# A change to a kernel

A Trainium2 kernel in raw Bass. Each change is traced through the code before it is run; then its result is given, and at the end why.

## The inputs

The reference program's inputs, by name, type and shape:

~~~text
L0_attn_a_hidden_states: float32 [16, 1024, 256]
L0_attn_a_w_qkv: float32 [768, 256]
L0_attn_a_b_qkv: float32 [768]
L0_attn_b_Wq: float32 [256, 256]
L0_attn_b_Wk: float32 [256, 256]
L0_attn_b_Wv: float32 [256, 256]
L0_attn_b_Wo: float32 [256, 256]
L0_attn_b_lambda_q1: float32 [8]
L0_attn_b_lambda_k1: float32 [8]
L0_attn_b_lambda_q2: float32 [8]
L0_attn_b_lambda_k2: float32 [8]
L0_attn_b_subln_g: float32 [16]
L0_ffn_cn_w1: float32 [256, 256]
L0_ffn_cn_b1: float32 [256]
L0_ffn_cn_w2: float32 [256, 128]
L0_ffn_cn_b2: float32 [128]
L0_ffn_cn_w3: float32 [128, 64]
L0_ffn_cn_b3: float32 [64]
L0_ffn_cn_w4: float32 [64, 1]
L0_ffn_cn_b4: float32 [1]
L0_ffn_gc_w1: float32 [256, 128]
L0_ffn_gc_b1: float32 [128]
L0_ffn_gc_w2: float32 [128, 64]
L0_ffn_gc_b2: float32 [64]
L0_ffn_gc_w3: float32 [64, 1]
L0_ffn_gc_b3: float32 [1]
L0_ffn_adaptive_range: float32 [1]
~~~

## The kernel

This version passes the check below. Parts that the changes do not touch are left out, as marked.

~~~python
from contextlib import ExitStack
import concourse.bass as bass
from concourse import mybir
F32 = mybir.dt.float32
BF16 = mybir.dt.bfloat16
ALU = mybir.AluOpType
ACT = mybir.ActivationFunctionType
AX = mybir.AxisListType
P = 128
N, D = 1024, 256
T = N // P
C = D // P
HALF = 512
NB = N // HALF
EPS = 1e-5
LB = 32
LH = 16
LD = D // LH
LC = LH // C
RB = N // LD
DH = 32
DD = 8
DP = DD // 2
VH = DH // 2
VW = 32
G = 4
PS = 3
NG = DH // G
# ... lines 29 to 35 left out
PB = 2
TT = PB * T
CH = PB * NB
LAMBDA_INIT = 0.8 - 0.6 * 2.718281828459045 ** (-0.3 * 12)
def build(nc, a, out, scratch, rows):
    B = a["x"].shape[0]
    PAIRS = B // PB
    with ExitStack() as ctx:
# ... lines 44 to 46 left out
        def sem(name):
            s = ctx.enter_context(nc.semaphore(name))
            sems.append(s)
            return s
        ps = ctx.enter_context(nc.psum_tensor("ps", [P, 8, HALF], F32))
        x = sb("x", [P, TT, D])
        hh = sb("hh", [P, 8 * N])
# ... lines 54 to 84 left out
        hmask = sb("hmask", [P, LC])
        sign = sb("sign", [P, C])
        st = sb("st", [P, TT, 6])
        mv = sb("mv", [P, TT, 2])
        rstd = sb("rstd", [P, TT])
        nhalf = sb("nhalf", [P, TT])
# ... lines 91 to 93 left out
        k7 = sb("k7", [P, 1])
# ... lines 95 to 97 left out
        work = sb("work", [P, 17408])
# ... lines 99 to 105 left out
        xin = vbuf[:, 4 * N:8 * N].rearrange("p (t d) -> p t d", t=TT)
# ... lines 107 to 112 left out
        s_c = sem("s_c")
# ... lines 114 to 129 left out
            def _(sp):
                sp.dma_start(xin[:, :, :], tokens(a["x"], 0, 0, TT)).then_inc(s_x0, 16)
                for dst, src in loads:
                    full = tuple(slice(None) for _ in src.shape)
                    sp.dma_start(dst[full], src).then_inc(s_w, 16)
                sp.wait_ge(s_w, 16 * len(loads))
                sp.wait_ge(s_x0, 16)
            @block.gpsimd
            def _(pool):
                pool.memset(nhalf[:, :], -0.5).then_inc(s_c, 1)
                pool.memset(none[:, :], -1.0).then_inc(s_c, 1)
                pool.wait_ge(s_c, 2)
# ... lines 142 to 145 left out
                def link(ins):
                    done[0] += 1
                    ins.then_inc(s_v0, 1)
                    v.wait_ge(s_v0, done[0])
# ... lines 150 to 167 left out
            def _(act):
                act.wait_ge(s_v0, 16)
                act.activation(lt[:, 2:4], lt[:, 0:2], ACT.Exp).then_inc(s_lam, 1)
        s_v1 = sem("s_v1")
        with nc.Block() as block:
            @block.vector
            def _(v):
                v.wait_ge(s_lam, 1)
                v.tensor_tensor(lt[:, 4:5], lt[:, 3:4], lt[:, 2:3], ALU.subtract).then_inc(s_v1, 1)
                v.wait_ge(s_v1, 1)
                v.tensor_scalar(nlam[:, :], lt[:, 4:5], -LAMBDA_INIT, None, ALU.add).then_inc(s_v1, 1)
# ... lines 179 to 191 stand in the diff
                    def normalised(n):
                        for t in range(4 * n, 4 * n + 4):
                            v.tensor_scalar(h[:, t, :], x[:, t, :], mv[:, t, 0:1], rstd[:, t:t + 1],
                                            ALU.subtract, ALU.mult).then_inc(s_h, 1)
                    def keep(n):
# ... lines 197 to 216 stand in the diff
                        pe.wait_ge(s_h, t + 1)
                        for c in range(C):
                            at = (t % 4) * P
                            mm = pe.transpose(ps[:, 4 * (t // T) + c * NB + t % T // 4, at:at + P],
                                              h[:, t, c * P:(c + 1) * P], ident[:, :])
                        mm.then_inc(s_tp, 1)
                @block.scalar
                def _(act):
                    for n in range(CH):
# ... lines 226 to 238 stand in the diff
            mx, zs, rz = (work[:, o + i * TT * LH:o + (i + 1) * TT * LH].rearrange("p (t h) -> p t h", t=TT)
                          for i in range(3))
            s_qk = sem("la_qk")
            s_qke = sem("la_qke")
            s_val = sem("la_val")
            s_z = sem("la_z")
            s_vz = sem("la_vz")
# ... lines 246 to 252 stand in the diff
            BLK = P // LB
            REGROUP = T + 3
            def qk_bank(b, k):
                return KV[k] * NB if b == 0 else VB + 2 * (k % 2)
            with nc.Block() as block:
                @block.tensor
                def _(pe):
# ... lines 260 to 271 left out
                    def v_piece(b, r):
                        pe.wait_ge(s_qke, (len(KV) + 3 if b else 1) + r // 2)
                        for t in (2 * r, 2 * r + 1):
                            for c in range(C):
                                mm = pe.matmul(ps[:, VB + r, (t % 2) * D:(t % 2 + 1) * D],
                                               hT[:, b, c, t * P:(t + 1) * P],
                                               w_qkv[:, c, 2 * D:3 * D], start=c == 0, stop=c == C - 1)
                        mm.then_inc(s_val, 1)
                    def scores(t):
                        b, tb = t // T, t % T
                        if tb == 0:
# ... lines 283 to 302 stand in the diff
                            for e in range(2):
# ... lines 304 to 310 stand in the diff
                    def regroup(b, k):
                        if k == 0:
                            pe.wait_ge(s_x, T * (b + 1))
                        if b == 0:
                            pe.wait_ge(s_vz, VR + k + 1)
# ... lines 316 to 326 left out
                    for r in range(VR):
                        v_piece(0, r)
                    for t in range(TT + 2):
                        if t < TT:
                            scores(t)
                        if t >= 2:
# ... lines 333 to 372 stand in the diff
                        return ps[:, t % 2, :].rearrange("p (h n) -> p h n", h=LH)
                    def maximum(t):
                        v.wait_ge(s_sc, C * (t + 1))
                        v.tensor_reduce(mx[:, t, :], scores_of(t), AX.X, ALU.max).then_inc(s_mx, 1)
                    def shift(t):
                        v.wait_ge(s_mx, t + 1)
# ... lines 379 to 392 left out
                    def residual(b, k):
                        c, i0 = k // 2, (k % 2) * 8
                        v.wait_ge(s_rg, 4 * b + k + 1)
                        xv, xi = (y[:, T * b + 4 * c:T * b + 4 * c + 4, i0 * LD:(i0 + 8) * LD]
                                  .rearrange("p h (i d) -> p h i d", d=LD) for y in (x, xin))
                        v.tensor_tensor(xv, xi, ps[:, VB + k, :].rearrange("p (i h d) -> p h i d", i=8, d=LD),
                                        ALU.add).then_inc(s_xs, 1)
                        if k % 2:
                            v.wait_ge(s_xs, 4 * b + k + 1)
                            for t in range(T * b + 4 * c, T * b + 4 * c + 4):
                                v.bn_stats(st[:, t, :], x[:, t, :])
                    for r in range(VR):
                        v_keep(0, r)
                    for t in range(TT + 1):
                        if t >= 1:
                            total(t - 1)
                        if t < TT:
                            maximum(t)
                        if t >= 1:
                            inverse(t - 1)
                        if t < TT:
# ... lines 414 to 423 stand in the diff
                def _(act):
                    def qk_keep(b, k):
                        m = KV[k]
                        act.wait_ge(s_qk, len(KV) * b + k + 1)
                        src = ps[:, qk_bank(b, k):qk_bank(b, k) + NB, :].rearrange("p b n -> p (b n)")
                        act.activation(qkT[:, b, m, :], src, ACT.Identity, bias=b_qk[:, m:m + 1]).then_inc(s_qke, 1)
                    def exponentials(t):
                        act.wait_ge(s_sd, t + 1)
                        if t >= 2:
                            act.wait_ge(s_pa, BLK * (t - 1))
                        act.activation(pr[t % 2], sd[t % 2], ACT.Exp, scale=LD ** -0.5).then_inc(s_pr, 1)
                    def place(t):
                        act.wait_ge(s_tr, t + 1)
# ... lines 437 to 443 stand in the diff
                    def keep(t):
                        b, tb = t // T, t % T
                        act.wait_ge(s_o, t + 1)
                        act.copy(hT[:, b, :, tb * P:(tb + 1) * P],
                                 ps[:, 2 + t % 2, 0:D].rearrange("p (c n) -> p c n", c=C)).then_inc(s_x, 1)
                    for k in range(len(KV)):
                        qk_keep(0, k)
                    for t in range(TT + 3):
                        if t < TT:
                            exponentials(t)
                        if 1 <= t <= TT:
                            place(t - 1)
                        if t >= 3:
# ... lines 457 to 467 stand in the diff
            tmp = [hT[:, chunk_of(n)[0], :, chunk_of(n)[1]] for n in range(CH)]
            sm = work[:, 16 * N:17 * N]
            gm = sm[:, 0:2 * PB].rearrange("p (c b) -> p c b", c=C)
            ga, gb, gt, gk, base = sm[:, 4:6], sm[0:64, 6:8], sm[:, 8:10], sm[:, 10:12], sm[:, 12:14]
# ... lines 472 to 475 left out
            s_l1, s_eu, s_ev = sem(f"{tag}_l1"), sem(f"{tag}_eu"), sem(f"{tag}_ev")
            s_gm, s_g, s_ga, s_bs = sem(f"{tag}_gm"), sem(f"{tag}_g"), sem(f"{tag}_ga"), sem(f"{tag}_bs")
            s_a1, s_l2, s_a2 = sem(f"{tag}_a1"), sem(f"{tag}_l2"), sem(f"{tag}_a2")
            s_l3, s_a3, s_l4, s_th = sem(f"{tag}_l3"), sem(f"{tag}_a3"), sem(f"{tag}_l4"), sem(f"{tag}_th")
            s_cr, s_rw = sem(f"{tag}_cr"), sem(f"{tag}_rw")
# ... lines 481 to 489 stand in the diff
                    def global_net(layer):
                        if layer == 0:
                            pe.wait_ge(s_gm, PB)
                            for c in range(C):
                                mm = pe.matmul(ps[:, 7, 0:2], g1[:, c, :], gm[:, c, :], start=c == 0,
                                               stop=c == C - 1)
                            mm.then_inc(s_g, 1)
                        elif layer == 1:
                            pe.wait_ge(s_ga, 1)
                            pe.matmul(ps[0:64, 7, 2:4], g2[:, :], ga, start=True, stop=True).then_inc(s_g, 1)
                        else:
                            pe.wait_ge(s_ga, 2)
                            pe.matmul(ps[:, 7, 4:6], g3r[:, :], gb, start=True, stop=True).then_inc(s_g, 1)
                    def layer1(n):
# ... lines 504 to 533 stand in the diff
                            for t in range(4):
# ... lines 535 to 553 stand in the diff
                        act.wait_ge(s_g, 1)
                        act.activation(ga, ps[:, 7, 0:2], ACT.Gelu, bias=c1[:, 0:1], scale=1.0 / N).then_inc(s_ga, 1)
                        act.wait_ge(s_g, 2)
                        act.activation(gb, ps[0:64, 7, 2:4], ACT.Gelu, bias=c2[:, 0:1]).then_inc(s_ga, 1)
                        act.wait_ge(s_g, 3)
# ... lines 559 to 582 stand in the diff
                    def last(group):
                        for n in group:
# ... lines 585 to 615 stand in the diff
                    def link(ins):
                        done[0] += 1
                        ins.then_inc(s_v, 1)
                        v.wait_ge(s_v, done[0])
# ... lines 620 to 633 stand in the diff
                        ck1, ck2, ck3 = (ck[:, b, i, :] for i in range(CYCLES))
                        v.wait_ge(s_ck[b], 16 * (CYCLES - 1))
                        link(v.tensor_tensor(f1[b], ck1, ck2, ALU.mult))
                        link(v.tensor_scalar(f2[b], f1[b], -1.0, 1.0, ALU.mult, ALU.add))
                        link(v.tensor_tensor(f3[b], ck1, ck2, ALU.add))
                        v.wait_ge(s_tz, NB * (b + 1))
# ... lines 640 to 647 left out
                        v.wait_ge(s_f, b + 1)
                    def blocks(y, t):
                        return y[:, t, :].rearrange("p (k q) -> p k q", k=4)
                    def add_twisted(b, t):
                        tt = T * b + t
                        hk, xk = blocks(h, tt), blocks(x, tt)
                        v.scalar_tensor_tensor(out=xk[:, 0:4:3, :], in0=hk[:, 2:0:-1, :], scalar=f7[b][:, t:t + 1],
# ... lines 655 to 721 stand in the diff
                            sp.dma_start(ck[:, b, i, :], rows[i, b, :].rearrange("(t p) -> p t", p=P),
# ... lines 723 to 730 stand in the diff
                    for b in range(PB):
                        sp.wait_ge(s_ck[b], 16 * (CYCLES - 1))
        def diff_project():
            UNITS = PB * 2
            room = [[work[:, (6 * i + k) * N:(6 * i + k + 1) * N] for k in range(6)] for i in range(2)]
# ... lines 736 to 841 left out
        s_tp, s_rz, s_nm, s_at, s_sq = (sem(f"do_{n}") for n in ("tp", "rz", "nm", "at", "sq"))
# ... lines 843 to 908 left out
        def diff_attention(project_pe, project_values, project_dve, project_pool, project_act, project_sp,
# ... lines 910 to 928 left out
            EB, OB = (4, 5, 6), 7
# ... lines 930 to 960 left out
            with nc.Block() as block:
# ... lines 962 to 1066 left out
                def _(v):
                    def reduce(m):
                        g, t, i, r = max_tile(m)
                        b = max_bank(m)
                        if m % STEPS == 0 and g >= 2:
                            v.wait_ge(s_mc, CUTS * (g - 1))
                        v.wait_ge(s_ms, NB * (m + 1))
                        v.tensor_reduce(mfull[:, g % 2, r // ROWS, i * T + t:i * T + t + 1],
                                        ps[:, b:b + NB, :].rearrange("p b n -> p (b n)"), AX.X,
                                        ALU.max).then_inc(s_mr, 1)
                    project_dve(v)
                    for m in range(LAST):
                        reduce(m)
                    for step in (combine, mean_square, normalise):
                        for j in range(2):
                            step(v, j)
# ... lines 1083 to 1086 left out
                        def link(ins):
                            done[0] += 1
                            ins.then_inc(s_mc, 1)
                            pool.wait_ge(s_mc, done[0])
# ... lines 1091 to 1100 left out
                        def link(ins):
                            done[0] += 1
                            ins.then_inc(s_ch, 1)
                            pool.wait_ge(s_ch, done[0])
# ... lines 1105 to 1128 left out
                def _(act):
# ... lines 1130 to 1154 left out
                    for e in CLOCK:
                        if e in EARLY:
                            keep_raw(EARLY.index(e))
                        if 0 <= e < LAST:
                            for n in range(NB):
                                exponentials(NB * e + n)
                        if at(e, TURN) is not None:
# ... lines 1162 to 1168 stand in the diff
                def _(pe):
                    def features(t):
                        if t == T:
# ... lines 1172 to 1193 left out
                @block.vector
                def _(v):
                    def residual(t):
                        v.wait_ge(s_wm, t + 1)
                        v.tensor_tensor(x[:, t, :], x[:, t, :], ps[:, 2 + t % 2, 0:D], ALU.add).then_inc(s_wx, 1)
                    def statistics(t):
                        v.wait_ge(s_wx, t + 1)
                        v.bn_stats(st[:, t, :], x[:, t, :])
                    for step in (combine, mean_square):
                        for j in (2, 3):
                            step(v, j)
                    for t in range(TT + 1):
                        if t < TT:
# ... lines 1207 to 1212 stand in the diff
                def _(pool):
# ... lines 1214 to 1219 stand in the diff
                        act.wait_ge(s_wt, t + 1)
# ... lines 1221 to 1235 stand in the diff
            nc.all_engine_barrier()
def rope_tables():
    import numpy as np
# ... lines 1239 to 1242 left out
def kernel(**inputs):
# ... lines 1244 to 1256 left out
    A, Bb, F = "L0_attn_a_", "L0_attn_b_", "L0_ffn_"
# ... lines 1258 to 1286 left out
    aps, ins = {}, {}
    for name, v in arrays.items():
        v = np.ascontiguousarray(v)
        ins["in_" + name] = v
        aps[name] = nc.dram_tensor("in_" + name, v.shape, mybir.dt.from_np(v.dtype), kind="ExternalInput").ap()
    shape = arrays["x"].shape
    out = nc.dram_tensor("out_0", shape, F32, kind="ExternalOutput").ap()
    scratch = nc.dram_tensor("scratch", (PB, 2, PARTS, 2, P, N), BF16, kind="Internal").ap()
# ... lines 1295 to 1298 left out
~~~

## The check

Each version is built for the chip and then run in the instruction-level simulator with its race detector on. The run must end, and the outputs must be finite and agree with the reference within bounds. A version can fail by a data race, a semaphore race, a deadlock, NaN or inf, wrong values, a read of memory that it has not written, or a refusal by the build. The simulator fills memory that was never written with NaN and refuses most reads of bytes that still belong to an earlier tile. The race detector takes semaphore waits and drains, with what follows from them, as order. Queue order serves between TensorE's matmuls and transposes, except in the row-tile case below; on another engine it does not order a compute instruction's write after an earlier compute instruction's read, whatever the distance. It also counts as data races, when nothing orders them, two engines on one PSUM bank and 32-partition quadrant, reads included; two matmuls from different row tiles of one tiling mode into one bank and quadrant; and two Pool instructions in which different Q7 cores both read or both write the same 16 partitions, the cores being counted from each operand's start partition. A wait on an engine's compute instruction covers its earlier compute instructions. Most reads of SBUF or PSUM bytes last written under another tensor's name are refused, padding included.

## Change 1, to the kernel above

~~~diff
--- before.py
+++ after.py
@@ -179,13 +179,34 @@
                 for t in range(TT):
                     v.bn_stats(st[:, t, :], xin[:, t, :]).then_inc(s_v1, 1)
                 v.wait_ge(s_v1, 2 + TT)
+                for t in range(TT):
+                    v.bn_aggr(mv[:, t, :], st[:, t, :]).then_inc(s_v1, 1)
+                v.wait_ge(s_v1, 2 + 2 * TT)
+                v.tensor_scalar(rstd[:, :], mv[:, :, 1], EPS, None, ALU.add).then_inc(s_v1, 1)
+            @block.gpsimd
+            def _(pool):
+                pool.wait_ge(s_v1, 3 + 2 * TT)
+                pool.tensor_tensor(rstd[:, :], rstd[:, :], nhalf[:, :], ALU.pow).then_inc(s_c, 1)
+                pool.wait_ge(s_c, 3)
             @block.sync
             def _(sp):
                 for r in (0, ROWS):
                     sp.dma_start(kop[r + KQ:r + KM, :, :, :], a["minus"]).then_inc(s_w, 16)
                 sp.wait_ge(s_w, 16 * (len(loads) + 2))
-        def layernorm(tag, x=x):
-            s_mv, s_rs, s_h, s_tp = (sem(f"{tag}_{n}") for n in ("mv", "rs", "h", "tp"))
+        def spread(v, norm, b):
+            s_mv, s_var, s_rs = norm
+            sequence = slice(T * b, T * (b + 1))
+            for t in range(T * b, T * (b + 1)):
+                v.bn_aggr(mv[:, t, :], st[:, t, :]).then_inc(s_mv, 1)
+            v.wait_ge(s_mv, T * (b + 1))
+            v.tensor_scalar(rstd[:, sequence], mv[:, sequence, 1], EPS, None, ALU.add).then_inc(s_var, 1)
+        def root(pool, norm, b):
+            s_mv, s_var, s_rs = norm
+            sequence = slice(T * b, T * (b + 1))
+            pool.wait_ge(s_var, b + 1)
+            pool.tensor_tensor(rstd[:, sequence], rstd[:, sequence], nhalf[:, sequence], ALU.pow).then_inc(s_rs, 1)
+        def layernorm(tag, norm=None, x=x):
+            s_h, s_tp = (sem(f"{tag}_{n}") for n in ("h", "tp"))
             with nc.Block() as block:
                 @block.vector
                 def _(v):
@@ -197,20 +218,19 @@
                         b, cols = chunk_of(n)
                         v.wait_ge(s_tp, 4 * (n + 1))
                         v.tensor_copy(hT[:, b, 1, cols], ps[:, 4 * b + NB + n % NB, :])
-                    for t in range(TT):
-                        v.bn_aggr(mv[:, t, :], st[:, t, :]).then_inc(s_mv, 1)
-                    v.wait_ge(s_mv, TT)
-                    v.tensor_scalar(rstd[:, :], mv[:, :, 1], EPS, None, ALU.add).then_inc(s_rs, 1)
-                    v.wait_ge(s_rs, 2)
+                    if norm:
+                        spread(v, norm, 1)
                     for n in range(CH + 1):
                         if n < CH:
+                            if norm and n % NB == 0:
+                                v.wait_ge(norm[2], n // NB + 1)
                             normalised(n)
                         if n >= 1:
                             keep(n - 1)
-                @block.gpsimd
-                def _(pool):
-                    pool.wait_ge(s_rs, 1)
-                    pool.tensor_tensor(rstd[:, :], rstd[:, :], nhalf[:, 0:TT], ALU.pow).then_inc(s_rs, 1)
+                if norm:
+                    @block.gpsimd
+                    def _(pool):
+                        root(pool, norm, 1)
                 @block.tensor
                 def _(pe):
                     for t in range(TT):
@@ -226,13 +246,16 @@
                         b, cols = chunk_of(n)
                         act.wait_ge(s_tp, 4 * (n + 1))
                         act.copy(hT[:, b, 0, cols], ps[:, 4 * b + n % NB, :])
-        def local_attention():
+        def local_attention(norm):
             qkT = work[:, 0:8 * N].rearrange("p (b m n) -> p b m n", b=PB, m=4)
-            zeroed = work[:, 8 * N:16 * N].rearrange("p (b k) -> p b k", b=PB)
-            vz = work[:, 8 * N:16 * N].rearrange("p (b t h w) -> p b t h w", b=PB, t=T, w=2 * LD)
-            vze = work[:, 8 * N:16 * N].rearrange("p (t j e s d) -> p t j e s d", t=TT, e=2, s=2, d=LD)
+            padded = work[:, 8 * N:12 * N]
+            vz = padded.rearrange("p (t h w) -> p t h w", t=T, w=2 * LD)
+            vze = padded.rearrange("p (t j e s d) -> p t j e s d", t=T, e=2, s=2, d=LD)
             PT = [low[:, 2 * N * i:2 * N * (i + 1)].rearrange("p (h n) -> p h n", h=LH) for i in range(2)]
-            kx = [hh[:, i * N:(i + 1) * N].rearrange("p (h n) -> p h n", h=LC) for i in range(4)]
+            cleared = [hh[:, 0:4 * N], work[:, 12 * N:16 * N]]
+            kx = [y.rearrange("p (c h n) -> p c h n", c=C, h=LC) for y in cleared]
+            PAIR = 2 * P
+            KXS = 16 * C * LC
             sd = [qf[:, i * HALF:(i + 1) * HALF].rearrange("p (h n) -> p h n", h=LH) for i in range(2)]
             pr = [qf[:, (2 + i) * HALF:(3 + i) * HALF].rearrange("p (h n) -> p h n", h=LH) for i in range(2)]
             o = 16 * N
@@ -246,7 +269,8 @@
             VB = 4
             KV = (2, 3, 0, 1)
             VR = T // 2
-            s_kx, s_sc, s_mx, s_sd = sem("la_kx"), sem("la_sc"), sem("la_mx"), sem("la_sd")
+            s_kx = [sem(f"la_kx{i}") for i in range(2)]
+            s_sc, s_mx, s_sd = sem("la_sc"), sem("la_mx"), sem("la_sd")
             s_pr, s_zs, s_rz, s_nm = sem("la_pr"), sem("la_zs"), sem("la_rz"), sem("la_nm")
             s_tr, s_pa, s_o, s_x = sem("la_tr"), sem("la_pa"), sem("la_o"), sem("la_x")
             s_rg, s_xs = sem("la_rg"), sem("la_xs")
@@ -283,20 +307,22 @@
                             pe.wait_ge(s_qke, len(KV) * (b + 1))
                         if t >= 2:
                             pe.wait_ge(s_sd, t - 1)
+                        pe.wait_ge(s_kx[t // 2 % 2], KXS * (t // 4 + 1))
                         for c in range(C):
-                            pe.wait_ge(s_kx, C * t + c + 1)
                             for k in range(BLK):
                                 r = slice(k * LB, (k + 1) * LB)
                                 mm = pe.matmul(ps[r, t % 2, c * 256:(c + 1) * 256],
                                                qkT[:, b, c, tb * P + k * LB:tb * P + (k + 1) * LB],
-                                               kx[(C * t + c) % len(kx)][:, :, r],
+                                               kx[t // 2 % 2][:, c, :, t % 2 * P + k * LB:t % 2 * P + (k + 1) * LB],
                                                start=True, stop=True)
                             mm.then_inc(s_sc, 1)
                     def values(t):
                         b, tb = t // T, t % T
                         pe.wait_ge(s_pa, BLK * (t + 1))
-                        if tb == 0:
-                            pe.wait_ge(s_vz, VR * (b + 1))
+                        if b == 0 and tb == 0:
+                            pe.wait_ge(s_vz, VR)
+                        if b and tb % 2 == 0:
+                            pe.wait_ge(s_vz, VR + tb // 2 + 1)
                         if t >= 2:
                             pe.wait_ge(s_x, t - 1)
                         for c in range(C):
@@ -304,7 +330,7 @@
                                 for j in range(4):
                                     i = LC * c + 2 * j + e
                                     mm = pe.matmul(ps[32 * j:32 * (j + 1), 2 + t % 2, c * P:(c + 1) * P],
-                                                   vz[:, b, tb, i, :], PT[t % 2][:, i, :], start=e == 0, stop=e == 1,
+                                                   vz[:, tb, i, :], PT[t % 2][:, i, :], start=e == 0, stop=e == 1,
                                                    skip_group_check=True)
                         mm.then_inc(s_o, 1)
                     pick = ident[:, :].rearrange("p (h e d) -> p e h d", e=2, d=LD)
@@ -333,40 +359,48 @@
                             values(t - 2)
                         if t < 4:
                             qk_piece(1, t)
-                        elif t < 8:
-                            v_piece(1, t - 4)
+                        elif t < 4 + 2 * VR and t % 2 == 0:
+                            v_piece(1, t // 2 - 2)
                         if REGROUP <= t < REGROUP + 4:
                             regroup(0, t - REGROUP)
                     for k in range(4):
                         regroup(1, k)
                 @block.gpsimd
                 def _(pool):
-                    for b in range(PB):
-                        pool.memset(zeroed[:, b, :], 0.0).then_inc(s_z, 1)
+                    pool.memset(cleared[0], 0.0).then_inc(s_z, 1)
+                    pool.memset(padded, 0.0).then_inc(s_z, 1)
+                    pool.memset(cleared[1], 0.0).then_inc(s_z, 1)
                     for i in range(2):
                         pool.memset(PT[i], 0.0).then_inc(s_z, 1)
-                    for t in range(TT):
-                        b, tb = t // T, t % T
-                        if tb == 0:
-                            pool.wait_ge(s_qke, len(KV) * b + 2)
+                    root(pool, norm, 0)
+                @block.sync
+                def _(sp):
+                    for j in range(TT // 2):
+                        b, at = j // (T // 2), j % (T // 2) * PAIR
+                        if j % (T // 2) == 0:
+                            sp.wait_ge(s_qke, len(KV) * b + 2)
+                        if j < 2:
+                            sp.wait_ge(s_z, (1, 3)[j])
+                        else:
+                            sp.wait_ge(s_sc, 2 * C * (j - 1))
                         for c in range(C):
-                            i = C * t + c
-                            if i >= len(kx):
-                                pool.wait_ge(s_sc, i - len(kx) + 1)
-                            pool.tensor_tensor(kx[i % len(kx)],
-                                               qkT[:, b, 2 + c, tb * P:(tb + 1) * P][:, None, :].to_broadcast([P, LC, P]),
-                                               hmask[:, :, None].to_broadcast([P, LC, P]), ALU.mult).then_inc(s_kx, 1)
+                            for i in range(LC):
+                                r = slice(LD * i, LD * (i + 1))
+                                sp.dma_start(kx[j % 2][r, c, i, :],
+                                             qkT[r, b, 2 + c, at:at + PAIR]).then_inc(s_kx[j % 2], 16)
                 @block.vector
                 def _(v):
                     bias = b_v[:, :].rearrange("p (j e d) -> p j e d", e=2, d=LD)
                     def v_keep(b, r):
-                        if r == 0:
-                            v.wait_ge(s_z, b + 1)
+                        if b == 0 and r == 0:
+                            v.wait_ge(s_z, 2)
+                        if b:
+                            v.wait_ge(s_o, 2 * r + 2)
                         v.wait_ge(s_val, VR * b + r + 1)
                         src = ps[:, VB + r, :].rearrange("p (t j e d) -> p t j e d", t=2, e=2, d=LD)
                         for i in range(2):
                             for e in range(2):
-                                ins = v.tensor_tensor(vze[:, T * b + 2 * r + i, :, e, e, :], src[:, i, :, e, :],
+                                ins = v.tensor_tensor(vze[:, 2 * r + i, :, e, e, :], src[:, i, :, e, :],
                                                       bias[:, :, e, :], ALU.add)
                         ins.then_inc(s_vz, 1)
                     def scores_of(t):
@@ -414,10 +448,12 @@
                             shift(t)
                         if t >= 1:
                             turn(t - 1)
-                        if 5 <= t < 9:
-                            v_keep(1, t - 5)
+                        if 5 <= t < 5 + 2 * VR and t % 2:
+                            v_keep(1, (t - 5) // 2)
                         if REGROUP < t <= REGROUP + 4:
                             residual(0, t - REGROUP - 1)
+                        if t == REGROUP + 4:
+                            spread(v, norm, 0)
                     for k in range(4):
                         residual(1, k)
                 @block.scalar
@@ -437,7 +473,7 @@
                         if t >= 2:
                             act.wait_ge(s_o, t - 1)
                         else:
-                            act.wait_ge(s_z, PB + t + 1)
+                            act.wait_ge(s_z, t + 4)
                         for k in range(BLK):
                             r = slice(k * LB, (k + 1) * LB)
                             act.copy(PT[t % 2][r, :, r], pr[t % 2][r]).then_inc(s_pa, 1)
@@ -457,11 +493,10 @@
                             keep(t - 3)
                         if t < 4:
                             qk_keep(1, t)
-        def ffn(tag, q=None):
+        def ffn(tag, norm, q=None):
             CYCLES = 3
             U, V, pre, a1 = ([work[:, (4 * i + n) * N:(4 * i + n + 1) * N].rearrange("p (m k) -> p m k", m=C)
                               for n in range(CH)] for i in range(4))
-            ah = work[:, 0:4 * N].rearrange("p (t d) -> p t d", t=TT)
             a2 = [qf[:, half(n)] for n in range(CH)]
             a3 = [qf[0:64, half(n)] for n in range(CH)]
             cr = [[low[:, half(CH * i + n)] for n in range(CH)] for i in range(CYCLES - 1)]
@@ -481,9 +516,16 @@
             s_ck = [sem(f"{tag}_ck{b}") for b in range(PB)]
             s_col, s_tz = sem(f"{tag}_col"), sem(f"{tag}_tz")
             s_tm, s_pre, s_q, s_y = sem(f"{tag}_tm"), sem(f"{tag}_pre"), sem(f"{tag}_q"), sem(f"{tag}_y")
-            s_v, s_p, s_ah, s_f = (sem(f"{tag}_{n}") for n in ("v", "p", "ah", "f"))
-            s_xt, s_xo, s_in, s_out = (sem(f"{tag}_{n}") for n in ("xt", "xo", "in", "out"))
-            GROUPS = ((0, 1), (2, 3))
+            s_v, s_p, s_f = (sem(f"{tag}_{n}") for n in ("v", "p", "f"))
+            s_xo, s_in, s_out = (sem(f"{tag}_{n}") for n in ("xo", "in", "out"))
+            A, Z = (0, 1), (2, 3)
+            ORDER = [(i, n) for i, group in ((0, A), (1, A), (0, Z), (2, A), (1, Z), (2, Z)) for n in group]
+            COUPLED = [(i, n) for i, n in ORDER if i < CYCLES - 1]
+            OPENED = [(0, 0), (0, 1), (0, 2), (1, 0), (1, 1), (0, 3), (2, 0), (2, 1), (1, 2), (1, 3), (2, 2), (2, 3)]
+            def nth(order, i, n):
+                return order.index((i, n)) + 1
+            def first_bank(n):
+                return 0 if n == 0 else 4
             with nc.Block() as block:
                 @block.tensor
                 def _(pe):
@@ -504,30 +546,28 @@
                         b, cols = chunk_of(n)
                         for k, w in enumerate((w1, w1t)):
                             if n >= 2:
-                                pe.wait_ge((s_eu, s_ev)[k], C * (n - 1))
+                                pe.wait_ge((s_eu, s_ev)[k], C * n)
                             for m in range(C):
-                                if n == CH - 1 and k == 1 and m == C - 1:
+                                if n == 1 and k == 1 and m == C - 1:
                                     pe.wait_ge(s_ga, 3)
                                 for c in range(C):
-                                    mm = pe.matmul(ps[:, 4 * (n % 2) + 2 * k + m, :], w[:, c, m * P:(m + 1) * P],
+                                    mm = pe.matmul(ps[:, first_bank(n) + 2 * k + m, :], w[:, c, m * P:(m + 1) * P],
                                                    hT[:, b, c, cols], start=c == 0, stop=c == C - 1)
                                 mm.then_inc(s_l1, 1)
-                                if n == CH - 1 and C * k + m < 3:
-                                    if k == 0 and m == 0:
-                                        pe.wait_ge(s_ev, C * (n - 1))
+                                if n == 1 and C * k + m < 3:
                                     global_net(C * k + m)
                     def layer2(i, n):
-                        pe.wait_ge(s_a1, C * (CH * i + n + 1))
+                        pe.wait_ge(s_a1, C * nth(OPENED, i, n))
                         if i == 0:
-                            pe.wait_ge((s_eu, s_ev)[n % 2], C * (3 + n // 2))
+                            pe.wait_ge((s_eu, s_ev)[n % 2], C * (1, 1, CH, CH)[n])
                         for c in range(C):
                             mm = pe.matmul(ps[:, 2 * n, :], w2[:, c, :], a1[n][:, c, :], start=c == 0, stop=c == C - 1)
                         mm.then_inc(s_l2, 1)
                     def layer3(i, n):
-                        pe.wait_ge(s_a2, CH * i + n + 1)
+                        pe.wait_ge(s_a2, nth(ORDER, i, n))
                         pe.matmul(ps[0:64, 2 * n + 1, :], w3[:, :], a2[n], start=True, stop=True).then_inc(s_l3, 1)
                     def layer4(i, n):
-                        pe.wait_ge(s_a3, CH * i + n + 1)
+                        pe.wait_ge(s_a3, nth(ORDER, i, n))
                         if i < CYCLES - 1:
                             pe.matmul(ps[:, 2 * n, :], w4r[:, :], a3[n], start=True, stop=True).then_inc(s_l4, 1)
                         else:
@@ -535,19 +575,26 @@
                                 mm = pe.matmul(ps[:, 2 * n + 1, t:t + 1], a3[n][:, t * P:(t + 1) * P], w4[:, :],
                                                start=True, stop=True)
                             mm.then_inc(s_col, 1)
-                    for n in range(CH):
-                        layer1(n)
-                    for i in range(CYCLES):
-                        for group in GROUPS:
-                            for layer in (layer2, layer3, layer4):
-                                for n in group:
-                                    layer(i, n)
+                    def layers(i, group):
+                        for layer in (layer2, layer3, layer4):
+                            for n in group:
+                                layer(i, n)
+                    layer1(0)
+                    layer1(1)
+                    layers(0, A)
+                    layer1(2)
+                    layers(1, A)
+                    layer1(3)
+                    layers(0, Z)
+                    layers(2, A)
+                    layers(1, Z)
+                    layers(2, Z)
                 @block.scalar
                 def _(act):
                     def layer1(n):
                         for m in range(C):
                             act.wait_ge(s_l1, 2 * C * n + m + 1)
-                            bank = ps[:, 4 * (n % 2) + m, :]
+                            bank = ps[:, first_bank(n) + m, :]
                             act.activation(a1[n][:, m, :], bank, ACT.Gelu, bias=b1[:, m:m + 1]).then_inc(s_a1, 1)
                             act.copy(U[n][:, m, :], bank).then_inc(s_eu, 1)
                     def global_net():
@@ -559,24 +606,24 @@
                         act.activation(gt, ps[:, 7, 4:6], ACT.Tanh, bias=hc3[:, 0:1], scale=0.5).then_inc(s_ga, 1)
                     def inner(i, group):
                         for n in group:
-                            act.wait_ge(s_l2, CH * i + n + 1)
+                            act.wait_ge(s_l2, nth(ORDER, i, n))
                             act.activation(a2[n], ps[:, 2 * n, :], ACT.Gelu, bias=b2[:, 0:1]).then_inc(s_a2, 1)
                         for n in group:
-                            act.wait_ge(s_l3, CH * i + n + 1)
+                            act.wait_ge(s_l3, nth(ORDER, i, n))
                             act.activation(a3[n], ps[0:64, 2 * n + 1, :], ACT.Gelu, bias=b3[:, 0:1]).then_inc(s_a3, 1)
                     def coupling(i, group):
                         for n in group:
-                            act.wait_ge(s_l4, CH * i + n + 1)
+                            act.wait_ge(s_l4, nth(COUPLED, i, n))
                             act.activation(cr[i][n], ps[:, 2 * n, :], ACT.Tanh, bias=hb4[:, 0:1],
                                            scale=0.5).then_inc(s_th, 1)
                             if i == 0 and n == 0:
                                 act.wait_ge(s_bs, 1)
-                            act.wait_ge(s_th, CH * i + n + 1)
+                            act.wait_ge(s_th, nth(COUPLED, i, n))
                             act.activation(cr[i][n], cr[i][n], ACT.Identity, bias=base[:, n // NB:n // NB + 1],
                                            scale=k3[:, 0:1]).then_inc(s_cr, 1)
                     def again(i, group):
                         for n in group:
-                            act.wait_ge(s_pre, CH * i + n + 1)
+                            act.wait_ge(s_pre, nth(COUPLED, i, n))
                             for m in range(C):
                                 act.activation(a1[n][:, m, :], pre[n][:, m, :], ACT.Gelu,
                                                bias=b1[:, m:m + 1]).then_inc(s_a1, 1)
@@ -585,31 +632,27 @@
                             act.wait_ge(s_col, n + 1)
                             act.activation(tz[:, 4 * n:4 * n + 4], ps[:, 2 * n + 1, 0:4], ACT.Tanh, bias=hb4[:, 0:1],
                                            scale=0.5).then_inc(s_tz, 1)
-                    def scaled(b):
-                        act.wait_ge(s_f, b + 1)
-                        for t in range(0, T, 2):
-                            act.activation(ah[:, T * b + t, :], h[:, T * b + t, :], ACT.Identity,
-                                           scale=f5[b][:, t:t + 1]).then_inc(s_ah, 1)
-                    A, Bg = GROUPS
-                    for n in range(CH):
-                        layer1(n)
+                    layer1(0)
+                    layer1(1)
                     global_net()
-                    for i in range(CYCLES - 1):
-                        inner(i, A)
-                        if i:
-                            again(i - 1, Bg)
-                        coupling(i, A)
-                        inner(i, Bg)
-                        again(i, A)
-                        coupling(i, Bg)
-                    i = CYCLES - 1
-                    inner(i, A)
-                    again(i - 1, Bg)
+                    inner(0, A)
+                    coupling(0, A)
+                    layer1(2)
+                    again(0, A)
+                    inner(1, A)
+                    coupling(1, A)
+                    layer1(3)
+                    again(1, A)
+                    inner(0, Z)
+                    coupling(0, Z)
+                    inner(2, A)
                     last(A)
-                    inner(i, Bg)
-                    scaled(0)
-                    last(Bg)
-                    scaled(1)
+                    again(0, Z)
+                    inner(1, Z)
+                    coupling(1, Z)
+                    again(1, Z)
+                    inner(2, Z)
+                    last(Z)
                 @block.vector
                 def _(v):
                     done = [0]
@@ -620,14 +663,19 @@
                     def rows_of(ap):
                         return ap[:, None, :].to_broadcast([P, C, HALF])
                     def couple(i, n):
-                        v.wait_ge(s_cr, CH * i + n + 1)
+                        v.wait_ge(s_cr, nth(COUPLED, i, n))
+                        if i == 0:
+                            v.wait_ge(s_eu, C * (n + 1))
+                            v.wait_ge(s_ev, C * (n + 1))
                         if i:
                             v.wait_ge(s_y, n + 1)
-                            v.wait_ge(s_a1, C * (CH + n + 1))
+                            v.wait_ge(s_a1, C * nth(OPENED, 1, n))
                         v.tensor_tensor(tmp[n], V[n], rows_of(cr[i][n]), ALU.mult).then_inc(s_tm, 1)
-                        v.wait_ge(s_tm, CH * i + n + 1)
+                        v.wait_ge(s_tm, nth(COUPLED, i, n))
                         v.tensor_tensor(pre[n], (pre if i else U)[n], tmp[n], ALU.add).then_inc(s_pre, 1)
                     def turned(n):
+                        v.wait_ge(s_pre, nth(COUPLED, 0, n))
+                        v.tensor_tensor(U[n], U[n], rows_of(cr[0][n]), ALU.mult).then_inc(s_q, 1)
                         v.wait_ge(s_q, n + 1)
                         v.tensor_tensor(V[n], V[n], U[n], ALU.subtract).then_inc(s_y, 1)
                     def factors(b):
@@ -655,67 +703,70 @@
                                                in1=xk[:, 0:4:3, :], op0=ALU.mult, op1=ALU.add).then_inc(s_p, 1)
                         v.scalar_tensor_tensor(out=xk[:, 1:3, :], in0=hk[:, 3::-3, :], scalar=f8[b][:, t:t + 1],
                                                in1=xk[:, 1:3, :], op0=ALU.mult, op1=ALU.add).then_inc(s_p, 1)
-                        if t % 2:
-                            v.wait_ge(s_p, 2 * tt + 2)
-                            v.scalar_tensor_tensor(out=x[:, tt, :], in0=h[:, tt, :], scalar=f5[b][:, t:t + 1],
-                                                   in1=x[:, tt, :], op0=ALU.mult, op1=ALU.add).then_inc(s_xo, 1)
+                        v.wait_ge(s_p, 2 * tt + 2)
+                        v.scalar_tensor_tensor(out=x[:, tt, :], in0=h[:, tt, :], scalar=f5[b][:, t:t + 1],
+                                               in1=x[:, tt, :], op0=ALU.mult, op1=ALU.add).then_inc(s_xo, 1)
                     def statistics(b):
                         for t in range(T * b, T * (b + 1)):
-                            v.wait_ge((s_xt, s_xo)[t % 2], t // 2 + 1)
+                            v.wait_ge(s_xo, t + 1)
                             v.bn_stats(st[:, t, :], x[:, t, :])
                     def keep(n):
                         for m in range(C):
                             v.wait_ge(s_l1, 2 * C * n + C + m + 1)
-                            v.tensor_copy(V[n][:, m, :], ps[:, 4 * (n % 2) + 2 + m, :]).then_inc(s_ev, 1)
+                            v.tensor_copy(V[n][:, m, :], ps[:, first_bank(n) + 2 + m, :]).then_inc(s_ev, 1)
                     for b in range(PB):
                         v.tensor_reduce(gm[:, :, b], hT[:, b, :, :], AX.X, ALU.add).then_inc(s_gm, 1)
-                    for n in range(CH):
-                        if n == CH - 1:
-                            v.wait_ge(s_ga, 3)
-                            link(v.tensor_tensor(gk, gt, k7[:, 0:1].to_broadcast([P, PB]), ALU.mult))
-                            v.tensor_scalar(base, gk, 0.1, None, ALU.add).then_inc(s_bs, 1)
-                        keep(n)
+                    keep(0)
+                    v.wait_ge(s_ga, 3)
+                    link(v.tensor_tensor(gk, gt, k7[:, 0:1].to_broadcast([P, PB]), ALU.mult))
+                    v.tensor_scalar(base, gk, 0.1, None, ALU.add).then_inc(s_bs, 1)
                     v.wait_ge(s_bs, 1)
-                    v.wait_ge(s_ev, C * CH)
-                    v.wait_ge(s_eu, C * CH)
-                    for n in range(CH):
-                        couple(0, n)
+                    keep(1)
+                    couple(0, 0)
+                    couple(0, 1)
+                    keep(2)
                     turned(0)
                     turned(1)
                     couple(1, 0)
                     couple(1, 1)
-                    turned(2)
-                    turned(3)
-                    couple(1, 2)
-                    couple(1, 3)
+                    keep(3)
                     if q is not None:
                         v.wait_ge(s_in, 16)
                         for t in range(TT):
                             v.bn_stats(st[:, t, :], xin[:, t, :])
-                    for b in range(PB):
-                        factors(b)
-                        for t in range(T):
-                            add_twisted(b, t)
-                        if q is None:
-                            statistics(b)
+                        for b in range(PB):
+                            spread(v, norm, b)
+                    couple(0, 2)
+                    couple(0, 3)
+                    turned(2)
+                    turned(3)
+                    factors(0)
+                    for t in range(T):
+                        if t == 3:
+                            couple(1, 2)
+                        if t == 4:
+                            couple(1, 3)
+                        add_twisted(0, t)
+                    if q is None:
+                        statistics(0)
+                        spread(v, norm, 0)
+                    factors(1)
+                    for t in range(T):
+                        add_twisted(1, t)
+                    if q is None:
+                        statistics(1)
                 @block.gpsimd
                 def _(pool):
-                    for n in range(CH):
-                        pool.wait_ge(s_pre, n + 1)
-                        pool.tensor_tensor(U[n], U[n], cr[0][n][:, None, :].to_broadcast([P, C, HALF]),
-                                           ALU.mult).then_inc(s_q, 1)
-                    for t in range(0, TT, 2):
-                        pool.wait_ge(s_ah, t // 2 + 1)
-                        pool.wait_ge(s_p, 2 * t + 2)
-                        pool.tensor_tensor(x[:, t, :], x[:, t, :], ah[:, t, :], ALU.add).then_inc(s_xt, 1)
+                    for b in range(PB if q is not None else 1):
+                        root(pool, norm, b)
                 @block.sync
                 def _(sp):
                     if q is not None:
                         sp.dma_start(xin[:, :, :], tokens(a["x"], (q + 1) % PAIRS, 0, TT)).then_inc(s_in, 16)
-                    for i in range(CYCLES - 1):
-                        for b in range(PB):
-                            k = PB * i + b
-                            sp.wait_ge(s_cr, CH * i + NB * (b + 1))
+                    for b in range(PB):
+                        for i in range(CYCLES - 1):
+                            k = (CYCLES - 1) * b + i
+                            sp.wait_ge(s_cr, nth(COUPLED, i, NB * b + NB - 1))
                             r0 = HALF * (CH * i + NB * b)
                             sp.dma_start(rows[i, b:b + 1, :], low[0:1, r0:r0 + N]).then_inc(s_rw, 16)
                             sp.wait_ge(s_rw, 16 * (k + 1))
@@ -723,8 +774,7 @@
                                          allow_slow_non_contiguous=True).then_inc(s_ck[b], 16)
                     if q is not None:
                         for t in range(0, TT, 2):
-                            sp.wait_ge(s_xt, t // 2 + 1)
-                            sp.wait_ge(s_xo, t // 2 + 1)
+                            sp.wait_ge(s_xo, t + 2)
                             sp.dma_start(tokens(out, q, t, t + 2), x[:, t:t + 2, :]).then_inc(s_out, 16)
                         sp.wait_ge(s_in, 16)
                         sp.wait_ge(s_out, 16 * TT // 2)
@@ -1162,7 +1212,7 @@
                             keep_maxima(at(e, TURN))
                         if tile_due(e, 1) is not None and tile_due(e, 1) % T == T - 1:
                             keep_output(tile_due(e, 1))
-        def diff_output():
+        def diff_output(norm):
             s_wt, s_we, s_wm, s_wx = (sem(f"do_{n}") for n in ("wt", "we", "wm", "wx"))
             with nc.Block() as block:
                 @block.tensor
@@ -1207,6 +1257,8 @@
                             residual(t)
                         if t >= 1:
                             statistics(t - 1)
+                        if t == T:
+                            spread(v, norm, 0)
                         if t in (1, 2):
                             normalise(v, t + 1)
                 @block.gpsimd
@@ -1214,6 +1266,7 @@
                     for step in (square, inverse_root):
                         for j in (2, 3):
                             step(pool, j)
+                    root(pool, norm, 0)
                 @block.scalar
                 def _(act):
                     for t in range(TT):
@@ -1221,15 +1274,16 @@
                         act.copy(aT[:, t // T, :, t % T * P:(t % T + 1) * P],
                                  ps[:, 4 + t % 4, 0:D].rearrange("p (c n) -> p c n", c=C)).then_inc(s_we, 1)
         with nc.Fori(0, PAIRS, hint_back_edge=True) as q:
-            layernorm("n1", xin)
-            local_attention()
-            layernorm("n2")
-            ffn("f1")
-            layernorm("n3")
+            n1, n2, n3, n4 = ([sem(f"n{i}_{n}") for n in ("mv", "var", "rs")] for i in (1, 2, 3, 4))
+            layernorm("n1", x=xin)
+            local_attention(n2)
+            layernorm("n2", n2)
+            ffn("f1", n3)
+            layernorm("n3", n3)
             diff_attention(*diff_project())
-            diff_output()
-            layernorm("n4")
-            ffn("f2", q)
+            diff_output(n4)
+            layernorm("n4", n4)
+            ffn("f2", n1, q)
             first, last = sems[nonloop].num, sems[-1].num
             assert [s.num for s in sems[nonloop:]] == list(range(first, last + 1))
             nc.vector.sem_clear(range(first, last + 1))
~~~

### Trace

1. Hunks in order.
   - Prologue: `bn_aggr`, `rstd` and the Pool `pow` now run once before the loop (`s_v1`, `s_c`).
   - New `spread` and `root` work per sequence on `mv`, `rstd`, `st`; `layernorm` runs only half 1, or nothing when `norm` is None.
   - `local_attention`: `padded` holds one sequence (work 8N:12N), `kx` is two pair slots (hh 0:4N, work 12N:16N) filled by SP DMAs on `s_kx[0..1]`; `v_piece`/`v_keep` of sequence 1 are re-timed; `s_z` is renumbered.
   - `ffn`: new issue order through `ORDER`, `COUPLED`, `OPENED`; layer 1 banks by `first_bank`; `turned` takes over the Pool multiply; `ah`, `s_ah`, `s_xt` go.
   - `diff_output`: `spread`/`root` for half 0. Main loop: `n1` to `n4` semaphores.

2. Prologue counts. `s_v1` reaches 2, then 18 after 16 stats, 34 after 16 aggregates, 35 after the add. Pool waits `3 + 2 * TT` = 35 and its `pow` takes `s_c` to 3, which it waits for. `nhalf` was filled before. In `layernorm("n1", x=xin)` no wait is left; the values come from an earlier block: the prologue first, `f2` later. The kernel already relies on block ends as order: `keep` copies into `hT` with no increment and the next block's PE reads it. Closed.

3. `spread`/`root` counts. Half 0: `s_mv` 8, `s_var` 1, `s_rs` 1. Half 1: 16, 2, 2. `layernorm` waits `norm[2]` for 1 at n=0 and 2 at n=2. In `f2` both halves run on `n1`, and Pool runs `root` twice; elsewhere once, with half 1 in the next block. Counts agree.

4. Does `bn_aggr` read `st` too soon after `bn_stats` on the Vector engine, with no semaphore between? In `local_attention` at t=15, `residual(0, 3)` writes `st` 4..7, then the aggregates go 0..7. `st[4]` is followed by stats 5, 6, 7 and aggregates 0 to 3 before its read: seven instructions. `st[7]` also has seven. In `f1` it is 8 stats then 8 aggregates, again seven between. `diff_output` at t=8 has seven aggregates before `st[7]`, and `f2` has fifteen. The Trainium skill (VectorE) measures the stale read between consecutive operations and says that one intervening operation removes it; it also says the compiler wants a semaphore. The check's text denies queue order on other engines for a write after a read "whatever the distance", which is not this case. It remains the point of doubt.

5. Write-after-read on those tensors: `mv` and `rstd` were last read by `normalised` in an earlier block. `st` half 1 is written while half 0 is aggregated, disjoint columns. Nothing overlaps.

6. `kx` fill. Each slot is 2·8·256 = 4096 columns = 4N. Each pair j issues 16 DMAs, 256 counts = `KXS`. Scores t=0 wait `s_kx[0]` ≥ 256 (j=0); t=2 wait `s_kx[1]` ≥ 256; t=4 wait `s_kx[0]` ≥ 512 (j=2); t=15 wait `s_kx[1]` ≥ 1024 (j=7). Can j=2's counts satisfy an earlier wait? SP waits `s_sc` ≥ 4 first, after tiles 0 and 1 both passed their wait for 256. For j=7 it waits 24, tiles up to 11, the last users of slot 1. Two pairs never share a semaphore in flight.

7. `kx` contents. Pool clears slot 0 (`s_z` 1), `padded` (2), slot 1 (3), `PT` (4, 5). SP waits (1, 3), `v_keep` 2, `place` 4 and 5. The DMA puts rows 16i..16i+15 into head i, the block-diagonal mask with 128 = 8·16 rows. The off-diagonal zeros are never overwritten. The source needs K (m=2, 3): `s_qke` ≥ 4b+2, and `KV` keeps 2, 3 first. The matmul slice `t % 2 * P + k * LB` selects tile t of the pair.

8. Shared `vz`. `v_keep(1, r)` overwrites tiles 2r, 2r+1 and waits `s_o` ≥ 2r+2, so `values(2r+1)` is done. `values(8)` waits `s_vz` ≥ 5, `values(10)` 6, `values(14)` 8. PE issues `v_piece(1, r)` at t=4, 6, 8, 10; Vector keeps at 5, 7, 9, 11. `regroup(0, k)` at t=11..14 waits `s_vz` ≥ 5+k before writing bank 4+k. At Vector t=11 it needs `s_o` 8, from PE t=9. No cycle, no bank reused early.

9. `ffn` banks. Layer 1: n=0 in 0..3, others in 4..7. n=2 waits `s_eu`, `s_ev` ≥ 4, n=3 waits 6: the previous chunk is read. `layer2(0, 0)` needs banks 0, 1 (`s_eu` 2), n=1 banks 2, 3 (`s_ev` 2), n=2 and 3 wait 8. Bank 7: the three `global_net` matmuls fall inside `layer1(1)`, and the fourth layer 1 group waits `s_ga` 3. ScalarE runs `layer1(1)` before its net; it needs only `s_l1` 6, issued before PE waits for `s_ga` 1. No deadlock.

10. Orders. ScalarE's `s_a1`: (0,0),(0,1),(0,2),(1,0),(1,1),(0,3),(2,0),(2,1),(1,2),(1,3),(2,2),(2,3), exactly `OPENED`. PE groups and `inner` both follow `ORDER`; `coupling` and Vector's `couple` follow `COUPLED`. Vector reaches `keep(3)` after `couple(1, 1)`, which needs only `coupling(1, A)`; PE's `layer1(3)` precedes `layers(0, Z)`. `factors(0)` needs `s_tz` 2 from `last(A)`, and ScalarE's `again(0, Z)` needs only `couple(0, 2..3)`, already issued. Closed.

11. Aliases. `tmp[n]` lies in `hT`: `couple(0, n)` follows `s_cr`, hence PE's layer 1 of that chunk, and the `gm` reduction through `s_gm` and `s_ga`. `turned` waits `s_pre` before writing `U` and `s_q` before writing `V`, which covers the earlier reads. `couple(1, n)` waits `s_y` for `tmp` and `s_a1` for ScalarE's read of `pre`. In `add_twisted`, `s_p` ≥ 2tt+2 and `s_xo` tt+1 still count. SP's row copies wait `s_cr` 2, 4, 6, 8; the output waits `s_xo` t+2.

12. Semaphores: +12 +1 −8 −4 = one more. `n1`'s `s_rs` increments are never waited for, but the block end precedes the clear.

13. Forecast: no count, bank or alias fails. The riskiest new access is `bn_aggr` after `bn_stats`, unsynchronised but at least seven Vector instructions apart; that separation closes it unless the detector demands a semaphore, which would be a data race. A pass is the more likely outcome.

Verdict before the run: it passes the check (chance of passing: 77 in 100).

### Result

The version failed with a data race.

~~~text
RaceCondition: Single-core race (core 0)
READ(st) without proper synchronization with prior op WRITE(st) which is DVE instruction #204, but this READ is only synchronized with DVE instructions through #203.
Prior Instruction I-1395 : DVE BNStats wait:S[la_xs]>=4 out=[dt.float32@st_set+24:[[96, 128], [1, 6]]] in=[dt.float32@x_set+1024:[[4096, 128], [1, 256]]] 
Current Instruction I-1403 : DVE BNStatsAggregate out=[dt.float32@mv_set+8:[[32, 128], [1, 2]]] in=[dt.float32@st_set+24:[[96, 128], [1, 6]]]  update:S[n2_mv]++1
~~~

## Trying a fix

Step 4's doubt is the fault: I-1403 aggregates `st` 4 (offset 24), written by #204, but `la_xs` ≥ 4 covers only #203. Each sequence's last `bn_stats` must increment a semaphore that `spread` awaits; `n2_mv` can carry it. `f1`, `f2` and `diff_output` need the same.

~~~diff
--- before.py
+++ after.py
@@ -197,7 +197,8 @@
             s_mv, s_var, s_rs = norm
             sequence = slice(T * b, T * (b + 1))
+            v.wait_ge(s_mv, (T + 1) * b + 1)
             for t in range(T * b, T * (b + 1)):
                 v.bn_aggr(mv[:, t, :], st[:, t, :]).then_inc(s_mv, 1)
-            v.wait_ge(s_mv, T * (b + 1))
+            v.wait_ge(s_mv, (T + 1) * (b + 1))
             v.tensor_scalar(rstd[:, sequence], mv[:, sequence, 1], EPS, None, ALU.add).then_inc(s_var, 1)
         def root(pool, norm, b):
@@ -435,5 +436,7 @@
                             v.wait_ge(s_xs, 4 * b + k + 1)
                             for t in range(T * b + 4 * c, T * b + 4 * c + 4):
-                                v.bn_stats(st[:, t, :], x[:, t, :])
+                                ins = v.bn_stats(st[:, t, :], x[:, t, :])
+                            if k == 3:
+                                ins.then_inc(norm[0], 1)
                     for r in range(VR):
                         v_keep(0, r)
@@ -710,5 +713,6 @@
                         for t in range(T * b, T * (b + 1)):
                             v.wait_ge(s_xo, t + 1)
-                            v.bn_stats(st[:, t, :], x[:, t, :])
+                            ins = v.bn_stats(st[:, t, :], x[:, t, :])
+                        ins.then_inc(norm[0], 1)
                     def keep(n):
                         for m in range(C):
@@ -733,7 +737,8 @@
                     if q is not None:
                         v.wait_ge(s_in, 16)
-                        for t in range(TT):
-                            v.bn_stats(st[:, t, :], xin[:, t, :])
                         for b in range(PB):
+                            for t in range(T * b, T * (b + 1)):
+                                ins = v.bn_stats(st[:, t, :], xin[:, t, :])
+                            ins.then_inc(norm[0], 1)
                             spread(v, norm, b)
                     couple(0, 2)
@@ -1249,5 +1254,7 @@
                     def statistics(t):
                         v.wait_ge(s_wx, t + 1)
-                        v.bn_stats(st[:, t, :], x[:, t, :])
+                        ins = v.bn_stats(st[:, t, :], x[:, t, :])
+                        if t % T == T - 1:
+                            ins.then_inc(norm[0], 1)
                     for step in (combine, mean_square):
                         for j in (2, 3):
~~~

`spread` now waits for 1 or 10 and, after eight aggregates, for 9 or 18. Each mark is on the last statistic of its sequence, so the wait covers all eight. Sequence 1's mark comes after `spread` 0 everywhere, so no count can be met early, and no semaphore is added. The remaining risk is a second fault in the reordered `ffn` or the `kx` DMAs, which the first race hid; their counts and aliases recount cleanly. Chance of passing: 83 in 100.

The patched version passed the check.

The pass confirms the cause and the patch; the patched version was not run on a chip. The patch cures the fault: each `spread` follows a completion wait on its sequence's last statistic. In `layernorm` the first wait repeats order that the block end already gives, and in `f2` sequence 1's statistics now follow sequence 0's aggregates. The `f1`, `f2` and `diff_output` hunks were not tested alone. No other place shows the gap.

## Why change 1 failed

The deciding rule is in the check's text: on VectorE only semaphore waits and drains, with what follows from them, order compute accesses, and queue order serves between TensorE's matmuls and transposes, except in the row-tile case. Before the change all aggregates in the loop stood in `layernorm`, a later block, whose boundary ordered them.

On a chip, the Trainium skill (VectorE) reports stale reads only between consecutive operations, removed by one intervening one. Here seven intervene, so harm is unlikely, though `bn_stats` itself was not run there.

The trace in hindsight. Step 4 counted the seven intervening instructions correctly. It then set the skill's remark about one intervening operation against the check's rule. It read "it does not order a write after an earlier read" as the only denial and treated a read after a write as outside it. The preceding sentence already limited order to semaphore waits and drains, and the sentence itself lets queue order serve between TensorE instructions only.

The prologue shows what was missing: its stats increment `s_v1`, and `v.wait_ge(s_v1, 2 + TT)` precedes the aggregates. In the failing version `spread` waits on `s_mv` only after its aggregates.

The gaps in `f1`, `diff_output` and the first half of `f2` were not run to failure. In `f2` the second half was already covered by the first `spread`'s wait on `s_mv`. Step 13 closed the risk by distance, which is evidence about a chip and not order for the detector.

To carry over. When a change moves a consumer into the same block as its producer on the same engine, and that engine is not TensorE, find the semaphore wait or drain that replaces the lost block boundary; under this check a count of intervening instructions is not order, even where the Trainium skill suggests the chip tolerates it.
